# A change to a kernel

A Trainium2 kernel in raw Bass. Each change is traced through the code before it is run; then its result is given, and at the end why.

## The inputs

From the reference program:

~~~python
kernel_name = 'mk_adaln_d1_jaxref_r8_9ac680'
_drawn_inputs = setup_inputs
def setup_inputs(seed: int=0):
    np.random.seed(seed)
    _w = jnp.asarray
    def _L0_attn_setup():
        import jax, jax.numpy as jnp
        import numpy as np
        B, S, D = (1, 512, 128)
        H, W = (16, 64)
        HD = D // H
        key = jax.random.key(seed)
        k1, k2, k3 = jax.random.split(key, 3)
        x = jax.random.normal(k1, (B, S, D), dtype=jnp.float32)
        w_qkv = jax.random.normal(k2, (D, 3 * D), dtype=jnp.float32) * 0.02
        w_out = jax.random.normal(k3, (D, D), dtype=jnp.float32) * 0.02
        return {'x': x, 'w_qkv': w_qkv, 'w_out': w_out}
    _L0_attn_in = _L0_attn_setup()
    def _L0_ffn_setup():
        import jax, jax.numpy as jnp
        import numpy as np
        DIM = 128
        HID = 352
        E = 8
        TOPK = 2
        B, S = (4, 128)
        key = jax.random.key(seed)
        k_x, k_g, k1, k2, k3 = jax.random.split(key, 5)
        scale_d = 1.0 / np.sqrt(DIM)
        scale_h = 1.0 / np.sqrt(HID)
        return {'x': jax.random.normal(k_x, (B, S, DIM), dtype=jnp.float32), 'Wg': jax.random.normal(k_g, (E, DIM), dtype=jnp.float32) * scale_d, 'W1': jax.random.normal(k1, (E, HID, DIM), dtype=jnp.float32) * scale_d, 'W3': jax.random.normal(k3, (E, HID, DIM), dtype=jnp.float32) * scale_d, 'W2': jax.random.normal(k2, (E, DIM, HID), dtype=jnp.float32) * scale_h}
    _L0_ffn_in = _L0_ffn_setup()
    _L0_c = _w((lambda *s: np.random.randn(*s).astype(np.float32) * 0.05)(8, 128))
    _L0_wmod = _w((lambda *s: np.random.randn(*s).astype(np.float32) * 0.05)(128, 6 * 128) * 128 ** (-0.5))
    _d = {'L0_attn_x': _L0_attn_in['x'], 'L0_attn_w_qkv': _L0_attn_in['w_qkv'], 'L0_attn_w_out': _L0_attn_in['w_out'], 'L0_ffn_Wg': _L0_ffn_in['Wg'], 'L0_ffn_W1': _L0_ffn_in['W1'], 'L0_ffn_W3': _L0_ffn_in['W3'], 'L0_ffn_W2': _L0_ffn_in['W2'], 'L0_c': _L0_c, 'L0_wmod': _L0_wmod}
    _x0 = _d['L0_attn_x']
    _d['L0_attn_x'] = jax.random.normal(jax.random.fold_in(jax.random.key(seed), 1), (8, 256, 128), dtype=_x0.dtype)
    del _x0
    return _d
def setup_inputs(seed=0):
    import zlib
    import numpy as np
    out = dict(_drawn_inputs(seed))
    spreads = {}
    factors = {'L0_attn_w_qkv': 8.0, 'L0_attn_w_out': 8.0}
    for name, (base, spread) in spreads.items():
        noise = np.random.default_rng([zlib.crc32(name.encode()), seed]).standard_normal(out[name].shape)
        drawn = base * np.exp(spread * noise) if base else spread * noise
        out[name] = jnp.asarray(drawn.astype(out[name].dtype))
    for name, factor in factors.items():
        out[name] = (out[name] * factor).astype(out[name].dtype)
    return out
~~~

## The kernel

This version passes the check below. Parts that the changes do not touch are left out, as marked.

~~~python
from contextlib import ExitStack
import concourse.bass as bass
from concourse import mybir
F32 = mybir.dt.float32
BF16 = mybir.dt.bfloat16
I32 = mybir.dt.int32
U32 = mybir.dt.uint32
ALU = mybir.AluOpType
ACT = mybir.ActivationFunctionType
AX_X = mybir.AxisListType.X
P = 128
B, S, D = 8, 256, 128
H, W = 16, 64
HD = D // H
E, TOPK, HID = 8, 2, 352
EPS = 1e-5
NT = B * S // P
TOKENS = B * S
REGION = TOKENS + P
N_ROWS = E * REGION + P
N_SLOTS = -(-(TOPK * TOKENS // P + E - 1) // 4) * 4
COUNTED = B - 3
N_EARLY = (COUNTED * TOPK * S - E * (P - 1)) // P
N_LATE = N_SLOTS - N_EARLY
# ... lines 25 to 28 left out
HIDP = 384
KT = HIDP // P
WE = 2 * HID + KT * D
# ... lines 32 to 35 left out
G = 2 * B
# ... lines 37 to 40 left out
def _columns(table, names):
    at = 0
    for name, n in names:
        table[name] = (at, at + n)
        at += n
    return at
N_CF = _columns(CF, [("ident", P), ("headmask", H), ("iota8", E), ("base8", E), ("tokid", 2 * NT),
                     ("padrow", PAY), ("half", NT)])
N_CR = _columns(CR, [("steps", E * NT), ("tri8", E * E), ("slot", N_LATE * E), ("region", E), ("fours", N_LATE // 4)])
N_CB = _columns(CB, [("ident", P), ("before", P), ("ones", P), ("region", E), ("late", 4 * W), ("none", 4 * W)])
CB_USED = CB["late"][0] + W
def build(nc, x, c_t, wqkv, wout, wmod, wg_t, we, cf, cr, cb, out):
    routed = nc.dram_tensor("routed", [N_ROWS, PAY], F32, kind="Internal").ap()
    ranked = nc.dram_tensor("ranked", [TOPK * TOKENS, D], F32, kind="Internal").ap()
    mod_rows = nc.dram_tensor("mod_rows", [B, 4 * D], F32, kind="Internal").ap()
    with ExitStack() as ctx:
        def sb(name, shape, dt=F32):
            return ctx.enter_context(nc.sbuf_tensor(name, shape, dt))
        def sem(name):
            return ctx.enter_context(nc.semaphore(name))
        pairs = [ctx.enter_context(nc.psum_tensor(f"pair{i}", [P, 1024], F32)) for i in range(4)]
        bank = [pairs[i // 2][:, (i % 2) * 512:(i % 2) * 512 + 512] for i in range(8)]
        X, Y, Z = pairs[0], pairs[1], pairs[2]
# ... lines 64 to 71 stand in the diff
        ct_sb = sb("ct_sb", [P, B])
        wqkv_sb = sb("wqkv_sb", [P, 3 * D])
        wout_sb = sb("wout_sb", [P, D])
        wmod_sb = sb("wmod_sb", [P, 6 * D])
        wg_sb = sb("wg_sb", [P, E])
        we_sb = sb("we_sb", [P, E * WE])
        silu_c = sb("silu_c", [P, B])
        warm = sb("warm", [P, 1])
        idle = sb("idle", [P, 512], BF16)
        mod_t = sb("mod_t", [P, 2 * B])
        mod_s = sb("mod_s", [B, 4 * D])
        mod_a = sb("mod_a", [B, 2, D])
        mod_b = sb("mod_b", [B, 2, D])
        mod_bc = sb("mod_bc", [P, B * 4 * D])
        quadmask = sb("quadmask", [P, 4])
        perm_o = sb("perm_o", [P, RCOLS])
        x_all = sb("x_all", [P, NT, D])
        stats = sb("stats", [P, NT, 6])
        mv = sb("mv", [P, NT * 2])
# ... lines 91 to 120 left out
        hot_2 = sb("hot_2", [P, E], BF16)
# ... lines 122 to 124 left out
        ends = sb("ends", [1, E])
# ... lines 126 to 140 left out
        table = sb("table", [1, 2 * N_SLOTS + E + 1], I32)
# ... lines 142 to 144 left out
        act1 = [sb(f"act1_{i}", [P, HID]) for i in range(2)]
        gated = [sb(f"gated{i}", [P, HIDP]) for i in range(2)]
# ... lines 147 to 163 left out
        ident, ident_b, headmask = cf_("ident"), cb_("ident"), cf_("headmask")
# ... lines 165 to 198 left out
        max_y = sem("max_y")
# ... lines 200 to 204 left out
        exp_x = sem("exp_x")
# ... lines 206 to 223 left out
        on_ready = sem("on_ready")
# ... lines 225 to 231 left out
        var2_ready = sem("var2_ready")
        rstd2_ready = sem("rstd2_ready")
        centred_ready = sem("centred_ready")
        h2_ready = sem("h2_ready")
        pay_ready = sem("pay_ready")
        h2t_done = sem("h2t_done")
        h2t_copied = sem("h2t_copied")
        gate_done = sem("gate_done")
        sc8_ready = sem("sc8_ready")
        top8_ready = sem("top8_ready")
        ix8_ready = sem("ix8_ready")
        hot1_ready = sem("hot1_ready")
        hot_ready = sem("hot_ready")
        hot2_ready = sem("hot2_ready")
        prefix_done = sem("prefix_done")
        junk_ready = sem("junk_ready")
        rows_ready = sem("rows_ready")
        scattered = [sem(f"scattered{i}") for i in range(2)]
        dve_link = sem("dve_link")
# ... lines 251 to 256 stand in the diff
        xt_loaded = [sem(f"xt_loaded{i}") for i in range(4)]
        xt_done = sem("xt_done")
        xt_copied = sem("xt_copied")
        ix_ready = sem("ix_ready")
        h1_done = sem("h1_done")
        h3_done = sem("h3_done")
        act1_ready = sem("act1_ready")
        gated_ready = sem("gated_ready")
        gt_done = sem("gt_done")
        gt_copied = sem("gt_copied")
        ye_done = sem("ye_done")
        ye_copied = sem("ye_copied")
        y_out = [sem(f"y_out{i}") for i in range(4)]
        fin_in = [sem(f"fin_in{i}") for i in range(PARTS)]
        ex_ready = sem("ex_ready")
        w_ready = sem("w_ready")
        weighted = sem("weighted")
        summed = sem("summed")
        gated_part = [sem(f"gated_part{i}") for i in range(PARTS)]
# ... lines 276 to 288 left out
        def late_fours(eng):
            eng.wait_ge(fours_ready, 1)
            return eng.value_load(table[0:1, 2 * N_SLOTS + E:2 * N_SLOTS + E + 1],
                                  min_val=(TOPK * TOKENS // P - N_EARLY) // 4, max_val=N_LATE // 4)
        WARM = (8, 5)
        def pad(eng, e, done):
            row = eng.value_load(table[0:1, 2 * N_SLOTS + e:2 * N_SLOTS + e + 1], min_val=0, max_val=N_ROWS - P)
            eng.dma_start(routed[bass.ds(row, P), :], cf_("padrow")).then_inc(done, 16)
        ACT_PADS = (5, 6, 7)
        STAGES = (("x", 2), ("h", 1), ("t", 0), ("y", -1))
        LOOPED = N_EARLY - 3
        STRAIGHT = LOOPED + 4
        def over_slots(eng, step, aside=None):
            aside = aside or (lambda i, at: None)
            for s in range(-2, STRAIGHT):
                if s == STRAIGHT - 1:
                    n = late_fours(eng)
                step(s, s % 4, [c for c, d in STAGES if s + d >= 0], lambda at: aside(s + 2, at))
# ... lines 307 to 311 left out
        def after(s, n):
            return not isinstance(s, int) or s >= n
        @block.sync
        def _(sp):
            xv = x.rearrange("b (a p) d -> p (b a) d", p=P)
            sp.dma_start(x_all[:, 0:2, :], xv[:, 0:2, :]).then_inc(ld_x0, 16)
            sp.dma_start(ct_sb[:, :], c_t).then_inc(ld_c, 16)
            sp.dma_start(wmod_sb[:, 0:2 * D], wmod[:, 0:2 * D]).then_inc(ld_c, 16)
            sp.dma_start(cf_sb[:, :], cf).then_inc(ld_x0, 16)
            sp.dma_start(wqkv_sb[:, :], wqkv).then_inc(ld_w, 16)
            sp.dma_start(wmod_sb[:, 2 * D:6 * D], wmod[:, 2 * D:6 * D]).then_inc(ld_m, 16)
            sp.dma_start(cb_sb[:, :], cb[:, 0:CB_USED]).then_inc(ld_b, 16)
            sp.dma_start(x_all[:, 2:NT, :], xv[:, 2:NT, :]).then_inc(ld_x, 16)
            wv = wout.rearrange("(j r e) n -> r j e n", j=4, r=2)
            for r in range(2):
                sp.dma_start(wout_sb[64 * r:64 * r + 64, :], wv[r]).then_inc(ld_o, 16)
            sp.dma_start(wg_sb[:, :], wg_t).then_inc(ld_o, 16)
            sp.dma_start(cr_sb[:, :], cr).then_inc(ld_o, 16)
            sp.wait_ge(mod_done, 1)
            sp.dma_start(mod_rows, mod_s[:, :]).then_inc(mod_out, 16)
            sp.wait_ge(mod_out, 16)
            sp.dma_start(mod_bc[:, :], mod_rows.rearrange("b n -> (b n)").partition_broadcast(P)).then_inc(mod_in, 16)
            sp.dma_start(we_sb[:, :], we).then_inc(ld_e, 16)
            def load(s, r):
                if after(s, 4):
                    sp.wait_ge(xt_done, s - 3)
                    sp.wait_ge(ix_ready, s - 3)
                row = sp.value_load(table[0:1, bass.ds(s, 1)], min_val=0, max_val=N_ROWS - P)
                sp.dma_start(xt_in[r][:, :], routed[bass.ds(row, P), :]).then_inc(xt_loaded[r], 16)
# ... lines 341 to 352 stand in the diff
                sp.wait_ge(r, 16 + 64 * (B // 2))
            n_fours = late_fours(sp)
            with sp.Fori(N_EARLY // 4, n_fours + N_EARLY // 4) as k:
                for r in range(4):
                    load(k * 4 + r, r)
            for r in range(4):
                sp.wait_ge(y_out[r], n_fours * 16 + 4 * N_EARLY)
            rv = ranked.rearrange("(t p k) d -> p t (k d)", k=TOPK, p=P)
            for i in range(PARTS):
                part = slice(PART * i, PART * (i + 1))
                sp.dma_start(fin_y[:, part, :, :].rearrange("p t k d -> p t (k d)"),
                             rv[:, part, :]).then_inc(fin_in[i], 16)
            ov = out.rearrange("b (a p) d -> p (b a) d", p=P)
            for i in range(PARTS):
                part = slice(PART * i, PART * (i + 1))
                sp.wait_ge(part_done[i], 1)
                sp.dma_start(ov[:, part, :], fin_b[:, part, :]).then_inc(fin_out, 16)
            sp.wait_ge(fin_out, 16 * PARTS)
        @block.tensor
        def _(pe):
            mm = pe.matmul
            def warm_up(n):
                for _ in range(n):
                    mm(bank[2], idle[:, 0:P], idle[:, :], start=True, stop=True)
            def norm_t(b):
                pe.wait_ge(normed_ready, b + 1)
                pe.transpose(M0[:, 0:P], normed[:, 0, :], ident)
                pe.transpose(M0[:, P:2 * P], normed[:, 1, :], ident).then_inc(nt_done, 1)
# ... lines 381 to 389 left out
            def scores(g):
                b, pair = g // 2, g % 2
                par = b % 2
                if g >= 2:
                    pe.wait_ge(exp_x, g - 1)
                if g >= 1:
                    pe.wait_ge(max_y, g)
# ... lines 397 to 420 left out
            def scores_t(g):
# ... lines 422 to 424 left out
                if g + 1 < G:
                    pe.wait_ge(max_x, g + 2)
                if g >= 1:
                    pe.wait_ge(exp_x, g)
                    pe.wait_ge(exp_z, g)
                    pe.wait_ge(o_copied, g)
                if pair == 0 and b >= 2:
                    pe.wait_ge(h2t_copied, b - 1)
# ... lines 433 to 475 left out
            def on_transpose(e, m):
                pe.wait_ge(on_ready, e + 1)
                for p in range(2):
                    last = pe.transpose(m[:, p * P:(p + 1) * P], o_n[:, p, :], ident)
                last.then_inc(ont_done, 1)
# ... lines 481 to 487 left out
            def h2_transpose(e, m):
                pe.wait_ge(h2_ready, e + 1)
                for p in range(2):
                    last = pe.transpose(m[:, p * P:(p + 1) * P], pay[e % 2][:, p, 0, 0:D], ident)
                last.then_inc(h2t_done, 1)
            GATE_AT, PREFIX_AT = 4 * RCOLS, 2 * P
            def gate(e, m):
                pe.wait_ge(h2t_copied, e + 1)
                for p in range(2):
                    at = GATE_AT + p * E
                    last = mm(m[:, at:at + E], h2_t[:, p, :], wg_sb[:, :], start=True, stop=True,
                              skip_group_check=True)
                last.then_inc(gate_done, 1)
            def prefix(e, m):
                pe.wait_ge(hot_ready, e + 1)
                for p in range(2):
                    at = m[:, PREFIX_AT + p * E:PREFIX_AT + (p + 1) * E]
                    mm(at, cb_("before"), hot_b[:, p, :], start=True, stop=False, skip_group_check=True)
                    if p:
                        mm(at, ones_b, hot_b[:, 0, :], start=False, stop=False, skip_group_check=True)
                    last = mm(at, ones_b, hot_sum[:, :], start=False, stop=True, skip_group_check=True)
                last.then_inc(prefix_done, 1)
            def count(m):
                mm(m[:, 0:E], ones_b, hot_sum[:, :], start=True, stop=True).then_inc(count_done, 1)
            def period0(b):
                if b < B:
                    scores(2 * b + 1)
                if b >= 2:
                    pe.wait_ge(exp_z, 2 * b)
                    h2_transpose(b - 2, Z1)
                if b + 1 < B:
                    project_qk(b + 1)
                if b >= 1:
                    pv(2 * b - 1)
                if b + 1 < B:
                    pe.wait_ge(negt_ready, 2 * b + 1)
                    project_v()
                if b < B:
                    scores_t(2 * b)
                if b == B - 1:
                    pe.wait_ge(rows_ready, COUNTED)
                    count(M1)
                if b + 1 < B:
                    pe.wait_ge(k_copied, b + 2)
                if b >= 2:
                    pe.wait_ge(x2_ready, b - 1)
                    gate(b - 2, M0)
                if b >= 1:
                    output_t(b - 1)
                if b < B:
                    if b + 1 < B:
                        pe.wait_ge(v_copied, b + 2)
                    else:
                        pe.wait_ge(count_read, 1)
                    neg_max_t(2 * b + 1)
            def period1(b):
                if b + 1 < B:
                    scores(2 * b + 2)
                if b >= 1:
                    pe.wait_ge(exp_z, 2 * b + 1)
                    on_transpose(b - 1, Z1)
                pv(2 * b)
                if b >= 2:
                    pe.wait_ge(sc8_ready, b - 1)
                    prefix(b - 2, M0)
# ... lines 553 to 566 left out
            pe.wait_ge(silu_done, 1)
            mm(Z0[:, 0:B], wmod_sb[:, D:2 * D], silu_c[:, :], start=True, stop=True)
            mm(Z0[:, B:2 * B], wmod_sb[:, 0:D], silu_c[:, :], start=True, stop=True).then_inc(mod_t_mm, 1)
            warm_up(WARM[1])
            pe.wait_ge(ld_x0, 32)
            norm_t(0)
            pe.wait_ge(ld_m, 16)
            mm(Z1[0:B, :], silu_c[:, :], wmod_sb[:, 2 * D:6 * D], start=True, stop=True).then_inc(mod_mm, 1)
            pe.wait_ge(ld_w, 16)
            project_qk(0)
            project_v()
            pe.wait_ge(ld_b, 16)
            scores(0)
            norm_t(1)
            pe.wait_ge(v_copied, 1)
            neg_max_t(0)
            pe.wait_ge(mod_t_ready, 1)
            pe.wait_ge(mod_done, 1)
            pe.wait_ge(ld_o, 64)
# ... lines 586 to 592 stand in the diff
            def weights(q, at, n):
                w = pe.snap(w_at[q], min_val=0, max_val=(E - 1) * WE)
                return we_sb[:, bass.ds(w + at, n)]
            def step(s, r, stages, aside):
                if "h" in stages:
                    n = (r + 1) % 2
                    pe.wait_ge(xt_copied, s + 2)
                    mm(H1_BANK[n][:, 0:HID], x_t[n][:, :], weights((r + 1) % 4, 0, HID), start=True,
# ... lines 601 to 606 stand in the diff
                        pe.wait_ge(table_ready, 2)
                    pe.reg_load(w_at[q], table[0:1, bass.ds(s + (2 + N_SLOTS), 1)])
# ... lines 609 to 620 stand in the diff
                    if after(s, 2):
                        pe.wait_ge(ye_copied, s - 1)
                    for k in range(KT):
                        last = mm(Y_BANK[:, 0:D], gated_t[n][:, k * P:(k + 1) * P],
                                  weights((r - 1) % 4, 2 * HID + k * D, D), start=(k == 0), stop=(k == KT - 1))
# ... lines 626 to 665 stand in the diff
                mm(at, ones_b, hot_2[:, :], start=False, stop=True, skip_group_check=True).then_inc(count_done, 1)
            over_slots(pe, step, aside)
        @block.scalar
        def _(act):
            act.wait_ge(ld_c, 32)
            act.activation(silu_c[:, :], ct_sb[:, :], ACT.Silu).then_inc(silu_done, 1)
            act.activation(warm[:, :], ct_sb[:, 0:1], ACT.Exp)
            def modulate(b):
                act.wait_ge(nt_done, b + 1)
                if b >= 1:
                    act.wait_ge(v_done, b)
                act.activation(h_t[:, W:WIN], M0[:, 0:S], ACT.Identity, bias=mod_t[:, B + b:B + b + 1],
                               scale=mod_t[:, b:b + 1]).then_inc(ht_ready, 1)
            def copy_qk(b):
                k_to = k_sb[b % 2]
                act.wait_ge(qk_done, b + 1)
                if b >= 1:
                    act.wait_ge(qm_ready, b)
                act.activation(q_sb[:, :], M0[:, 0:S], ACT.Copy, scale=float(HD) ** -0.5).then_inc(q_copied, 1)
# ... lines 685 to 690 left out
            def exp_to(g, half):
                src, done = (X, exp_x) if half == 0 else (Z, exp_z)
                act.wait_ge(f_done, g + 1)
                act.activation(pt[:, 2 * half:2 * half + 2, :].rearrange("p j k -> p (j k)"), src[:, :],
                               ACT.Exp).then_inc(done, 1)
# ... lines 696 to 703 left out
            def copy_on_t(e, m):
                act.wait_ge(ont_done, e + 1)
                act.copy(on_t[:, :, :].rearrange("p a d -> p (a d)"), m[:, 0:2 * P]).then_inc(ont_copied, 1)
            def copy_pay(e):
                act.wait_ge(h2_ready, e + 1)
                act.copy(pay[e % 2][:, :, 1, 0:D], pay[e % 2][:, :, 0, 0:D]).then_inc(pay_ready, 1)
            def copy_h2t(e, m):
                act.wait_ge(h2t_done, e + 1)
                act.copy(h2_t[:, :, :].rearrange("p a d -> p (a d)"), m[:, 0:2 * P]).then_inc(h2t_copied, 1)
            def period0(b):
                if b >= 2:
                    copy_h2t(b - 2, Z1)
                if b + 1 < B:
                    copy_qk(b + 1)
                if b >= 1:
                    copy_output(2 * b - 1)
                if b + 1 < B:
                    copy_v(b + 1)
                if b < B:
                    exp_to(2 * b, 0)
                    copy_neg_max(2 * b + 1)
                    exp_to(2 * b, 1)
            def period1(b):
                if b >= 1:
                    copy_on_t(b - 1, Z1)
                copy_output(2 * b)
                if b >= 2:
                    copy_pay(b - 2)
# ... lines 732 to 738 stand in the diff
            act.wait_ge(zeroed, 1)
            act.wait_ge(lanes_zeroed, 6)
            act.wait_ge(ld_x0, 32)
            modulate(0)
            copy_qk(0)
            copy_v(0)
            modulate(1)
            copy_neg_max(0)
# ... lines 747 to 760 stand in the diff
                        act.wait_ge(h3_done, s + 1)
                    act.copy(x_t[r % 2][:, :], XT_BANK[:, 0:P]).then_inc(xt_copied, 1)
                if "y" in stages:
                    q = (r - 1) % 4
                    act.wait_ge(ye_done, s)
# ... lines 766 to 785 stand in the diff
            act.wait_ge(w_ready, 1)
            for i in range(PARTS):
                act.wait_ge(fin_in[i], 16)
                for t in range(PART * i, PART * (i + 1)):
                    last = act.activation(fin_b[:, t, :], fin_y[:, t, 1, :], ACT.Copy, scale=w_lo[:, t:t + 1])
                last.then_inc(weighted, 1)
        @block.vector
        def _(dve):
            links = [0]
            def link(ins):
                links[0] += 1
                ins.then_inc(dve_link, 1)
                dve.wait_ge(dve_link, links[0])
            dve.memset(idle[:, :], 0.0).then_inc(idle_ready, 1)
            dve.memset(h_t[:, 0:W], 0.0)
            dve.memset(nd[:, :, :, :].rearrange("p s j i -> p (s j i)"), 0.0)
            for i in range(2):
                last = dve.memset(gated[i][:, HID:HIDP], 0.0)
            last.then_inc(zeroed, 1)
# ... lines 805 to 822 left out
            def neg_max(g):
# ... lines 824 to 826 left out
                for half, (src, done) in enumerate(((X, max_x), (Y, max_y))):
# ... lines 828 to 830 left out
                dve.wait_ge(max_y, g + 1)
# ... lines 832 to 836 left out
            def divide_output(e):
# ... lines 838 to 841 left out
                dve.tensor_tensor(o_n[:, :, :].rearrange("p a (r g d) -> p (a r) g d", r=2, g=8),
                                  rv[:, :, 0:64].rearrange("p x (g d) -> p x g d", g=8),
                                  rden[:, :, :].unsqueeze(3).to_broadcast([P, 4, 8, HD]),
                                  ALU.mult).then_inc(on_ready, 1)
# ... lines 846 to 862 left out
            def centre_2(e):
                for p in range(2):
                    last = dve.scalar_tensor_tensor(out=centred[:, p, :], in0=x_tile(e * 2 + p), scalar=mv2[:, p, 0:1],
                                                    in1=mod(e, 1), op0=ALU.subtract, op1=ALU.mult)
                last.then_inc(centred_ready, 1)
# ... lines 868 to 880 left out
            def choose_experts(e, m):
                dve.wait_ge(gate_done, e + 1)
                dve.tensor_copy(sc8[:, :, :].rearrange("p a e -> p (a e)"),
                                m[:, GATE_AT:GATE_AT + 2 * E]).then_inc(sc8_ready, 1)
                dve.wait_ge(sc8_ready, e + 1)
# ... lines 886 to 899 left out
                dve.wait_ge(hot_ready, e + 1)
                dve.tensor_tensor(hot_2[:, :], hot_b[:, 0, :], hot_b[:, 1, :], ALU.add).then_inc(hot2_ready, 1)
            def place_rows(e, m):
                dve.wait_ge(prefix_done, e + 1)
                dve.tensor_tensor(junk[:, :, :, :], hot[:, :, :, :],
                                  m[:, PREFIX_AT:PREFIX_AT + 2 * E].rearrange("p (a e) -> p a e", a=2).unsqueeze(2)
                                  .to_broadcast([P, 2, TOPK, E]), ALU.mult).then_inc(junk_ready, 1)
            def choose_rows(e):
                dve.wait_ge(hot2_ready, e + 1)
                dve.tensor_tensor(hot_sum[:, :], hot_sum[:, :], hot_2[:, :], ALU.add)
                dve.wait_ge(junk_ready, e + 1)
                with nc.allow_low_precision(reason="one term of a sum is not zero, and whole"):
                    dve.tensor_reduce(row_u[e % 2][:, :], junk[:, :, :, :].rearrange("p a k e -> p (a k) e"), AX_X,
                                      ALU.add).then_inc(rows_ready, 1)
            def read_counts(m, n):
                dve.wait_ge(count_done, n)
                dve.tensor_copy(ends[:, :], m[0:1, 0:E]).then_inc(count_read, 1)
            def table_tiles(early):
# ... lines 918 to 925 stand in the diff
                if not early:
                    link(dve.tensor_tensor(tiles_e[:, :], tiles_e[:, :], used[:, 0:E], ALU.subtract))
            def table_sums(early):
                link(dve.tensor_tensor(cum_m[:, :, :], cr_("tri8").rearrange("p (e f) -> p e f", e=E),
                                       tiles_e[:, :].unsqueeze(1).to_broadcast([1, E, E]), ALU.mult))
                dve.tensor_tensor(jump[:, :], cr_("region") if early else hop[:, :], tiles_e[:, :], ALU.subtract)
                link(dve.tensor_reduce(cum_e[:, :], cum_m[:, :, :], AX_X, ALU.add))
            def table_passed(n):
                slots = cr_("slot").rearrange("p (s e) -> p s e", e=E)[:, 0:n, :]
                link(dve.tensor_tensor(ge[:, 0:n, :], slots, cum_e[:, :].unsqueeze(1).to_broadcast([1, n, E]), ALU.is_ge))
                dve.tensor_reduce(slot_e[:, 0:n], ge[:, 0:n, :], AX_X, ALU.add)
                link(dve.tensor_tensor(ge_t[:, 0:n, :], ge[:, 0:n, :], jump[:, :].unsqueeze(1).to_broadcast([1, n, E]),
                                       ALU.mult))
            def table_rows(n, first):
                link(dve.tensor_reduce(slot_t[:, 0:n], ge_t[:, 0:n, :], AX_X, ALU.add))
                dve.tensor_scalar(slot_e[:, 0:n], slot_e[:, 0:n], float(E - 1), None, ALU.min)
                slots = cr_("slot").rearrange("p (s e) -> p s e", e=E)[:, 0:n, 0]
                link(dve.scalar_tensor_tensor(out=slot_t[:, 0:n], in0=slot_t[:, 0:n], scalar=used[:, 0:1], in1=slots,
                                              op0=ALU.add, op1=ALU.add))
                dve.tensor_scalar(table[:, N_SLOTS + first:N_SLOTS + first + n], slot_e[:, 0:n], float(WE), None, ALU.mult)
                dve.tensor_scalar(table[:, first:first + n], slot_t[:, 0:n], float(E * REGION // P), float(P),
                                  ALU.min, ALU.mult).then_inc(table_ready, 1)
            def table_used():
                link(dve.tensor_scalar(taken[:, 1:], cum_e[:, :], float(N_EARLY), None, ALU.min))
# ... lines 950 to 985 left out
            def period0(b):
                if b < B:
                    neg_max(2 * b + 1)
                if b == B - 1:
                    read_counts(M1, 1)
                if b >= 1:
                    divide_output(b - 1)
                if b >= 2:
                    choose_experts(b - 2, M0)
                if b == 0:
                    norm_stats(4, 4)
                if b == 1:
                    norm_stats(12, 4)
                if b + 2 < B:
                    norm(b + 2, 3 if b < 2 else 4 if b < 4 else 5)
            def period1(b):
# ... lines 1002 to 1005 left out
                    dve.wait_ge(mod_in, 16)
                if b == B - 1:
                    table_tiles(True)
                    table_sums(True)
                    table_passed(N_EARLY)
                    table_rows(N_EARLY, 0)
                if b >= 1:
                    add_residual(b - 1, M0)
                if b >= 2:
                    place_rows(b - 2, M0)
                if b >= 1:
                    stats_2(b - 1)
                if b >= 2:
                    choose_rows(b - 2)
                if b >= 1:
                    aggregate_2(b - 1)
                    variance_2(b - 1)
                    centre_2(b - 1)
                    modulate_2(b - 1)
# ... lines 1025 to 1031 stand in the diff
                dve.wait_ge(ex_ready, 2)
                link(dve.tensor_scalar(exd[:, :], ex[:, :], 1.0, None, ALU.add))
                link(dve.reciprocal(w_hi[:, :], exd[:, :]))
# ... lines 1035 to 1040 stand in the diff
                        add_residual(B - 1, XT_BANK)
                        place_rows(B - 2, XT_BANK)
                    if at == "b":
                        stats_2(B - 1)
                        choose_rows(B - 2)
                    if at == "c":
# ... lines 1047 to 1075 stand in the diff
            def step(s, r, stages, aside):
                aside("a")
                if "h" in stages:
                    n = (r + 1) % 2
                    dve.wait_ge(h3_done, s + 2)
                    dve.wait_ge(act1_ready, s + 2)
                    if after(s, 1):
                        dve.wait_ge(gt_done, s)
                    dve.tensor_tensor(gated[n][:, 0:HID], H3_BANK[n][:, 0:HID], act1[n][:, :],
                                      ALU.mult).then_inc(gated_ready, 1)
                aside("b")
                if "h" in stages:
                    q = (r + 1) % 4
                    dve.wait_ge(xt_loaded[q], (s + 1 - q) * 4 + 16)
                    if after(s, 3):
                        dve.wait_ge(y_out[q], (s + 1 - q) * 4)
                    dve.tensor_copy(ix_u[q][:, :], xt_in[q][:, D:D + 1]).then_inc(ix_ready, 1)
                if "t" in stages:
                    dve.wait_ge(gt_done, s + 1)
                    if after(s, 2):
                        dve.wait_ge(ye_done, s - 1)
                    dve.tensor_copy(gated_t[r % 2][:, :], GT_BANK[r % 2][:, 0:HIDP]).then_inc(gt_copied, 1)
                aside("c")
            over_slots(dve, step, aside)
# ... lines 1100 to 1110 left out
        def _(pool):
# ... lines 1112 to 1145 left out
            def rows_chosen(e):
                pool.wait_ge(rows_ready, e + 1)
                pool.wait_ge(pay_ready, e + 1)
            def scatter_tile(e, p):
                for k in range(TOPK):
                    at = bass.IndirectOffsetOnAxis(ap=row_u[e % 2][:, 2 * p + k:2 * p + k + 1], axis=0)
                    pool.indirect_dma_start(routed[:, :], at, pay[e % 2][:, p, k, :], None).then_inc(scattered[e % 2], 16)
            pool.wait_ge(ld_x0, 32)
            inv_std(1, 0, 2)
            block4 = ident.rearrange("p (j k d) -> p j k d", j=4, k=4)
# ... lines 1156 to 1167 left out
            for b in range(B):
                if b + 1 < B:
                    mask_k(b + 1, 4)
                if b >= 3:
                    pool.wait_ge(pv_done, 2 * b)
                    scatter_tile(b - 3, 1)
                if b + 1 < B:
                    mask_q(b + 1)
                if b == 0:
                    inv_std(4, 8, 4)
                    pool.wait_ge(mod_in, 16)
                if b == 1:
                    inv_std(5, 12, 4)
                if b >= 1:
                    inv_std2(b - 1)
                if b >= 2:
                    rows_chosen(b - 2)
                    scatter_tile(b - 2, 0)
                gate_wout(b)
            pool.wait_ge(pv_done, G)
            scatter_tile(B - 3, 1)
            inv_std2(B - 1)
            def store(s, q):
                pool.reg_add(slots, slots, 1)
                pool.wait_ge(ld_x0, 32)
                pool.wait_ge(ye_copied, slots)
                pool.wait_ge(ix_ready, slots)
# ... lines 1195 to 1212 stand in the diff
                    store(k * 4 + q, q)
            for i in POOL_PARTS:
                pool.wait_ge(summed, i + 1)
                finish_part(pool, i)
def constants():
    import numpy as np
    f = np.zeros((P, N_CF), np.float32)
    put = lambda name, a: f.__setitem__((slice(None), slice(*CF[name])), np.broadcast_to(a, (P, CF[name][1] - CF[name][0])))
    row = np.arange(P)[:, None]
    put("ident", np.eye(P))
    put("headmask", row // HD == np.arange(H))
    put("iota8", np.arange(E))
    put("base8", np.arange(E) * REGION)
    put("tokid", (np.arange(2 * NT) // 2 * P + row) * TOPK + np.arange(2 * NT) % 2)
    put("padrow", np.where(np.arange(PAY) == D, OUT_OF_RANGE, 0.0))
    put("half", -0.5)
    v = np.zeros((1, N_CR), np.float32)
    put = lambda name, a: v.__setitem__((slice(None), slice(*CR[name])), a)
    put("steps", np.tile(np.arange(NT) * P, E))
# ... lines 1232 to 1237 left out
    put("ident", np.eye(P))
# ... lines 1239 to 1245 left out
def kernel(L0_attn_x, L0_attn_w_qkv, L0_attn_w_out, L0_ffn_Wg, L0_ffn_W1, L0_ffn_W3, L0_ffn_W2, L0_c, L0_wmod):
# ... lines 1247 to 1253 left out
    w2t[:, :HID] = w2.transpose(0, 2, 1)
    w2t = w2t.reshape(E, KT, P, D).transpose(2, 0, 1, 3).reshape(P, E, KT * D)
# ... lines 1256 to 1267 left out
~~~

## The check

Each version is built for the chip and then run in the instruction-level simulator with its race detector on. The run must end, and the outputs must be finite and agree with the reference within bounds. A version can fail by a data race, a semaphore race, a deadlock, NaN or inf, wrong values, a read of memory that it has not written, or a refusal by the build. The simulator fills memory that was never written with NaN and refuses most reads of bytes that still belong to an earlier tile.

## Change 1, to the kernel above

~~~diff
--- before.py
+++ after.py
@@ -64,8 +64,8 @@
         Z0, Z1, M0, M1 = bank[4], bank[5], bank[6], bank[7]
         S_BANKS = (bank[0], bank[1], bank[2], bank[3])
         F_BANKS = (bank[0], bank[1], bank[4], bank[5])
-        XT_BANK, H1_BANK, H3_BANK = bank[0], bank[1:3], bank[3:5]
-        GT_BANK, Y_BANK = (bank[5], bank[7]), bank[6]
+        XT_BANK, H1_BANK, H3_BANK = bank[2], (bank[3], bank[0]), (bank[7], bank[1])
+        GT_BANK, Y_BANK = (bank[5], bank[4]), bank[6]
         cf_sb = sb("cf_sb", [P, N_CF])
         cr_sb = sb("cr_sb", [1, N_CR])
         cb_sb = sb("cb_sb", [P, CB_USED], BF16)
@@ -251,6 +251,7 @@
         count_done = sem("count_done")
         count_read = sem("count_read")
         table_ready = sem("table_ready")
+        ends_ready = sem("ends_ready")
         fours_counted = sem("fours_counted")
         fours_ready = sem("fours_ready")
         padded = [sem(f"padded{i}") for i in range(2)]
@@ -341,12 +342,14 @@
             sp.wait_ge(table_ready, 1)
             for r in range(2):
                 sp.wait_ge(scattered[r], 16 + 64 * ((COUNTED + 1 - r) // 2))
-            for s in range(N_EARLY):
+            for s in range(N_EARLY - 1):
                 load(s, s % 4)
-            sp.wait_ge(table_ready, 2)
+            sp.wait_ge(ends_ready, 1)
             sp_pads = [e for e in range(E) if e not in ACT_PADS]
             for e in sp_pads:
                 pad(sp, e, padded[0])
+            load(N_EARLY - 1, (N_EARLY - 1) % 4)
+            sp.wait_ge(table_ready, 2)
             sp.wait_ge(padded[0], 16 * len(sp_pads))
             sp.wait_ge(padded[1], 16 * len(ACT_PADS))
             for r in scattered:
@@ -586,7 +589,6 @@
             for b in range(B):
                 period0(b)
                 period1(b)
-            period0(B)
             pe.wait_ge(ld_e, 16)
             pe.wait_ge(table_ready, 1)
             w_at = [pe.alloc_register(f"w_at{q}") for q in range(4)]
@@ -601,6 +603,13 @@
                        stop=True).then_inc(h1_done, 1)
                     mm(H3_BANK[n][:, 0:HID], x_t[n][:, :], weights((r + 1) % 4, HID, HID), start=True,
                        stop=True).then_inc(h3_done, 1)
+                aside("mid")
+                if "t" in stages:
+                    pe.wait_ge(gated_ready, s + 1)
+                    for k in range(KT):
+                        last = pe.transpose(GT_BANK[r % 2][:, k * P:(k + 1) * P],
+                                            gated[r % 2][:, k * P:(k + 1) * P], ident)
+                    last.then_inc(gt_done, 1)
                 if "x" in stages:
                     q = (r + 2) % 4
                     if isinstance(s, int) and s + 2 == N_EARLY:
@@ -609,12 +618,6 @@
                     pe.wait_ge(xt_loaded[q], (s + 2 - q) * 4 + 16)
                     aside("before x")
                     pe.transpose(XT_BANK[:, 0:P], xt_in[q][:, 0:D], ident).then_inc(xt_done, 1)
-                if "t" in stages:
-                    pe.wait_ge(gated_ready, s + 1)
-                    for k in range(KT):
-                        last = pe.transpose(GT_BANK[r % 2][:, k * P:(k + 1) * P],
-                                            gated[r % 2][:, k * P:(k + 1) * P], ident)
-                    last.then_inc(gt_done, 1)
                 if "y" in stages:
                     n = (r - 1) % 2
                     pe.wait_ge(gt_copied, s)
@@ -626,40 +629,39 @@
                     last.then_inc(ye_done, 1)
                 aside("end")
             def aside(i, at):
+                if at == "mid":
+                    if i == 2:
+                        on_transpose(B - 1, XT_BANK)
+                    if i == 5:
+                        gate(B - 1, XT_BANK)
+                    if i == 6:
+                        prefix(B - 1, XT_BANK)
+                        pe.wait_ge(rows_ready, B - 1)
+                        pe.wait_ge(hot2_ready, B)
+                        count_all(XT_BANK)
                 if at == "before x":
                     if i == 0:
-                        pe.wait_ge(exp_x, G)
-                        pe.wait_ge(h2t_copied, B - 1)
-                        pe.wait_ge(on_ready, B)
-                        pe.wait_ge(sc8_ready, B - 1)
+                        pe.wait_ge(max_y, G)
                     if i == 2:
                         pe.wait_ge(ont_copied, B)
                     if i == 3:
                         pe.wait_ge(x2_ready, B)
                         pe.wait_ge(junk_ready, B - 1)
+                    if i == 5:
+                        pe.wait_ge(sc8_ready, B)
                     if i == 6:
-                        pe.wait_ge(h2t_copied, B)
-                    if i == 7:
-                        pe.wait_ge(sc8_ready, B)
-                    if i == 9:
                         pe.wait_ge(junk_ready, B)
                         pe.wait_ge(count_read, 2)
                 if at == "end":
-                    if i in (1, 2, 5, 6, 8):
+                    if i == 1:
+                        period0(B)
+                    if i in (2, 4):
                         pe.wait_ge(xt_copied, i + 1)
-                    if i == 1:
-                        on_transpose(B - 1, XT_BANK)
                     if i == 2:
                         prefix(B - 2, XT_BANK)
                         out_project(B - 1, XT_BANK)
-                    if i == 5:
+                    if i == 4:
                         h2_transpose(B - 1, XT_BANK)
-                    if i == 6:
-                        gate(B - 1, XT_BANK)
-                    if i == 8:
-                        prefix(B - 1, XT_BANK)
-                        pe.wait_ge(rows_ready, B - 1)
-                        count_all(XT_BANK)
             def count_all(m):
                 at = m[:, 0:E]
                 mm(at, ones_b, hot_sum[:, :], start=True, stop=False, skip_group_check=True)
@@ -732,7 +734,8 @@
                 exp_to(2 * b + 1, 0)
                 if b + 1 < B:
                     copy_neg_max(2 * b + 2)
-                exp_to(2 * b + 1, 1)
+                if b + 1 < B:
+                    exp_to(2 * b + 1, 1)
                 if b + 2 < B:
                     modulate(b + 2)
             act.wait_ge(mod_t_ready, 1)
@@ -747,14 +750,16 @@
             for b in range(B):
                 period0(b)
                 period1(b)
-            period0(B)
+            def silu_h1(s, r):
+                n = (r + 1) % 2
+                act.wait_ge(h1_done, s + 2)
+                if after(s, 1):
+                    act.wait_ge(gated_ready, s)
+                act.activation(act1[n][:, :], H1_BANK[n][:, 0:HID], ACT.Silu).then_inc(act1_ready, 1)
             def step(s, r, stages, aside):
-                if "h" in stages:
-                    n = (r + 1) % 2
-                    act.wait_ge(h1_done, s + 2)
-                    if after(s, 1):
-                        act.wait_ge(gated_ready, s)
-                    act.activation(act1[n][:, :], H1_BANK[n][:, 0:HID], ACT.Silu).then_inc(act1_ready, 1)
+                if "h" in stages and after(s, 0):
+                    silu_h1(s, r)
+                aside("mid")
                 if "x" in stages:
                     act.wait_ge(xt_done, s + 3)
                     if after(s, 0):
@@ -766,20 +771,25 @@
                     if after(s, 5):
                         act.wait_ge(y_out[q], (s - 1 - q) * 4)
                     act.copy(y_sb[q][:, :], Y_BANK[:, 0:D]).then_inc(ye_copied, 1)
-                aside("a")
+                aside("end")
             def aside(i, at):
-                if i == 0:
-                    copy_pay(B - 2)
-                if i == 1:
-                    copy_on_t(B - 1, XT_BANK)
-                if i == 4:
-                    copy_pay(B - 1)
-                if i == 5:
-                    copy_h2t(B - 1, XT_BANK)
-                if i == 11:
-                    act.wait_ge(table_ready, 2)
-                    for e in ACT_PADS:
-                        pad(act, e, padded[1])
+                if at == "mid":
+                    if i == 2:
+                        copy_on_t(B - 1, XT_BANK)
+                if at == "end":
+                    if i == 0:
+                        exp_to(G - 1, 1)
+                    if i == 1:
+                        period0(B)
+                        silu_h1(-1, 3)
+                        copy_pay(B - 2)
+                    if i == 4:
+                        copy_h2t(B - 1, XT_BANK)
+                        copy_pay(B - 1)
+                    if 7 <= i < 7 + len(ACT_PADS):
+                        if i == 7:
+                            act.wait_ge(ends_ready, 1)
+                        pad(act, ACT_PADS[i - 7], padded[1])
             over_slots(act, step, aside)
             act.wait_ge(ex_ready, 1)
             act.activation(ex[:, :], exd[:, :], ACT.Exp).then_inc(ex_ready, 1)
@@ -918,8 +928,6 @@
                 dve.wait_ge(count_read, 1 if early else 2)
                 link(dve.scalar_tensor_tensor(out=n_e[:, :], in0=ends[:, :], scalar=float(P - 1) if early else 0.0,
                                               in1=cf_("base8", 1), op0=ALU.subtract, op1=ALU.subtract))
-                if not early:
-                    dve.tensor_copy(table[:, 2 * N_SLOTS:2 * N_SLOTS + E], ends[:, :])
                 link(dve.tensor_tensor(cmp_e[:, :, :], n_e[:, :].unsqueeze(2).to_broadcast([1, E, NT]),
                                        cr_("steps").rearrange("p (e j) -> p e j", e=E), ALU.is_gt))
                 link(dve.tensor_reduce(tiles_e[:, :], cmp_e[:, :, :], AX_X, ALU.add))
@@ -1025,7 +1033,6 @@
             for b in range(B):
                 period0(b)
                 period1(b)
-            period0(B)
             def difference():
                 dve.tensor_tensor(exd[:, :], top_v[:, :, 1], top_v[:, :, 0], ALU.subtract).then_inc(ex_ready, 1)
             def rank_weights():
@@ -1035,6 +1042,7 @@
                 dve.tensor_tensor(w_lo[:, :], ex[:, :], w_hi[:, :], ALU.mult).then_inc(w_ready, 1)
             def aside(i, at):
                 if i == 1 and at == "c":
+                    period0(B)
                     table_used()
                 if i == 3:
                     if at == "a":
@@ -1047,29 +1055,31 @@
                         aggregate_2(B - 1)
                         variance_2(B - 1)
                 if i == 4:
+                    if at == "a":
+                        centre_2(B - 1)
                     if at == "b":
-                        centre_2(B - 1)
-                    if at == "c":
                         modulate_2(B - 1)
-                if i == 7 and at == "a":
+                if i == 5 and at == "b":
                     choose_experts(B - 1, XT_BANK)
-                if i == 9:
-                    if at == "a":
+                if i == 6:
+                    if at == "b":
                         read_counts(XT_BANK, 2)
                         place_rows(B - 1, XT_BANK)
-                    if at == "b":
+                        dve.wait_ge(count_read, 2)
+                        dve.tensor_copy(table[:, 2 * N_SLOTS:2 * N_SLOTS + E], ends[:, :]).then_inc(ends_ready, 1)
+                    if at == "c":
                         choose_rows(B - 1)
                         table_tiles(False)
-                    if at == "c":
+                if i == 7:
+                    if at == "a":
                         table_sums(False)
-                if i == 10:
-                    if at == "a":
+                    if at == "b":
                         table_passed(N_LATE)
                     if at == "c":
                         table_rows(N_LATE, N_EARLY)
                         link(dve.tensor_scalar(begun[:, :], cr_("fours"), cum_e[:, E - 1:E], None, ALU.is_lt))
                         dve.tensor_reduce(fours[:, :], begun[:, :], AX_X, ALU.add).then_inc(fours_counted, 1)
-                if i == 11 and at == "c":
+                if i == 8 and at == "a":
                     dve.wait_ge(fours_counted, 1)
                     dve.tensor_copy(table[:, 2 * N_SLOTS + E:], fours[:, :]).then_inc(fours_ready, 1)
                     difference()
@@ -1195,18 +1205,17 @@
                 pool.indirect_dma_start(ranked[:, :], bass.IndirectOffsetOnAxis(ap=ix_u[q][:, 0:1], axis=0),
                                         y_sb[q][:, :], None, bounds_check=TOPK * TOKENS - 1,
                                         oob_is_err=False).then_inc(y_out[q], 16)
-            store(0, 0)
             rows_chosen(B - 2)
             scatter_tile(B - 2, 0)
+            store(0, 0)
+            scatter_tile(B - 2, 1)
             store(1, 1)
-            scatter_tile(B - 2, 1)
-            for s in range(2, 6):
-                store(s, s % 4)
+            store(2, 2)
             rows_chosen(B - 1)
             scatter_tile(B - 1, 0)
-            store(6, 2)
+            store(3, 3)
             scatter_tile(B - 1, 1)
-            for s in range(7, 12):
+            for s in range(4, 12):
                 store(s, s % 4)
             with pool.Fori(3, late_fours(pool) + N_EARLY // 4) as k:
                 for q in range(4):
~~~

### Trace

1. The hunks in order.
- Banks: XT 0→2; H1 (1,2)→(3,0); H3 (3,4)→(7,1); GT (5,7)→(5,4); Y stays 6.
- New semaphore `ends_ready`.
- Sync: loads 0..10, wait `ends_ready`, pads, load 11, then `table_ready` 2.
- PE: `period0(B)` moves to the end of i=1, "t" goes before "x", asides are re-timed, and four waits at i=0 become `max_y` G.
- ACT: `exp_to(15,1)` moves to i=0 end; `period0(B)`, `silu_h1(-1,3)`, `copy_pay(6)` to i=1 end; pads to i=7..9.
- DVE: `ends` is copied to `table[80:88]` at i=6; `period0(B)` moves to i=1 "c"; the batch 7 work moves earlier.
- Pool: scatters move ahead of stores.

2. Constants. N_EARLY = (2560-1016)//128 = 12, N_SLOTS = 40, N_LATE = 28, STRAIGHT = 13. Straight trips run s = -2..12, with i = s+2 = 0..14.

3. i=0. PE transposes tile 0 into bank 2. Was bank 2 still being read? Its last content is `scores(15)` in Y, read by `neg_max(15)`; `pe.wait_ge(max_y, G)` with G = 16 closes it. `F_BANKS` (0,1,4,5) excludes 2 and 3, so the later `scores_t(15)` does not touch it. ACT copies the tile (`xt_copied` 1), then runs `exp_to(15,1)`, so `exp_z` reaches 16.

4. i=1, s=-1, r=3, n=0. PE waits `xt_copied` 1 and writes H1 in bank 3 (free by `max_y` 16) and H3 in bank 7 (M1). M1's printed user is `count(M1)`, closed by `pe.wait_ge(count_read, 1)`. `neg_max_t(15)` comes after that wait and probably lands there; its copy precedes the first `xt_copied` on ACT's FIFO queue. PE then runs `period0(8)`: `h2_transpose(6,Z1)`, `pv(15)`, `gate(6,M0)`, `output_t(7)`. Could `pv(15)` overwrite the unread H3 in bank 7? The body of `pv` is left out. `scores_t(g)` waits `o_copied` g before writing banks 0,1,4,5, and `project_v` needs only `negt_ready`, which fits pv in Z0 (bank 4). `GATE_AT = 4 * RCOLS` fits `output_t` in M0. The printed lines show no clash.

5. Cycle at i=1? DVE needs `act1_ready` 1, which comes after ACT's `period0(B)`. That needs `h2t_done` 7 and pv 15 from PE, which needs `exp_z` 16 (given at i=0) and `h2_ready` 7 and `x2_ready` 7 (DVE period1(7), already issued). DVE's own `period0(B)` follows its multiply and waits for `gate_done` and the output, which PE issues without needing it. No cycle.

6. i=2, s=0, n=1. H goes to banks 0 and 1. The wait `exp_x` G was removed. Is `exp_to(15,0)` finished? ACT executes it before the tile-0 copy, and PE has waited `xt_copied` 2 and `exp_z` 16; the Trainium skill states ScalarE's queue is strict FIFO. Then `on_transpose(7, XT_BANK)`: tile 1 has left bank 2 by the `xt_copied` 2 wait in "h". It waits `on_ready` 8, supplied by DVE i=1 "c". "t" writes GT bank 5: `h2t_copied` 7 was awaited in `gate(6)`. "x" follows `ont_copied` 8, given by ACT at "mid" before its own x wait.

7. End of i=2: `xt_copied` 3, then `prefix(6)` and `out_project(7)` in bank 2. Prefix starts first and finishes before the next start flag, so clearing bits costs nothing. DVE i=3 "a" reads both. PE's x at i=3 waits `x2_ready` 8 and `junk_ready` 7.

8. i=3, s=1. GT[1] is bank 4: `exp_z` 16 has passed, and `output_t(7)` consumes the copied pv result. Y writes bank 6: `divide_output(7)` is closed by `on_ready` 8 and the gate read by `hot_ready` 7 inside `prefix(6)`, so dropping the `sc8_ready` wait is covered.

9. Ring reuse with "t" before "x". H tile s+1 overwrites tile s-1: "t" at step s-1 waited `gated_ready` s. GT tile s overwrites s-2: "y" at s-1 waited `gt_copied` s-1. XT tile s+2: "h" waited `xt_copied` s+2. Gated tile s+1: DVE waits `gt_done` s. A middle trip s=5 gives 5, 4, 7, 5; the loop keeps the same order.

10. i=4 to 6. DVE i=4 "b" gives `h2_ready` 8; PE end waits `xt_copied` 5 and transposes; ACT end copies. PE i=5 "mid" `gate(7)` waits `h2t_copied` 8; x waits `sc8_ready` 8 from DVE i=5 "b", whose multiply needs PE's h, ACT's silu and `gt_done` 3 from the trip before. PE i=6 "mid": `prefix(7)` waits `hot_ready` 8, then `rows_ready` 7, `hot2_ready` 8, `count_all`. Is `hot_sum` complete through batch 6 and unchanged? `choose_rows(6)` runs at DVE i=3, before `choose_experts(7)` at i=5. `choose_rows(7)` at i=6 "c" follows `read_counts`, which waited `count_done` 2. x waits `junk_ready` 8 and `count_read` 2, so bank 2 is free.

11. Table. DVE waits `count_read` 2 before copying `ends` to elements 80..87, with `ends_ready` on that copy. Both pad users wait `ends_ready` 1. Later DVE writes touch 12..39, 52..79 and 88 only. Pads write rows from the final end of each expert; tile 11 holds rows of the first five batches, below it; late loads wait both `padded` counts. ACT pads total 3×16 = 48, as awaited.

12. SP cycle? load 10 needs `xt_done` 7 (PE i=6) and `ix_ready` 7 (DVE i=7); `ends_ready` needs tiles up to 5 only. Tile 11 is wanted at i=11. PE's `table_ready` 2 at s=10 is met from DVE i=7 "c". ACT pads at i=9 need at most tile 9. No cycle.

13. Pool. store 0 now waits `rows_ready` 7 (DVE i=3 "b") and `pay_ready` 7 (ACT i=1). DVE first needs `y_out[0]` 16 at s=3. store 3 waits `rows_ready` 8 (DVE i=6 "c"), while DVE wants `y_out[3]` only at s=6; s=5 wants store 2, which is ahead. ACT wants `y_out[0]` at s=5. `inv_std2(7)` precedes the scatters and depends only on DVE i=3 "c".

14. ACT's `7 <= i < 7 + len(ACT_PADS)` would trouble a symbolic i. The looped call is in left-out lines 307 to 311, so it stays open.

15. Weighing: no fault found. The riskiest access is H3 of tile 0 in bank 7 held across `period0(B)`, closed as far as printed by `count_read` 1, ACT's order before `xt_copied` 1, and pv and gate lying in other banks. A pass is forecast, with residual risk in the unseen bodies.

Verdict before the run: it passes the check (chance of passing: 82 in 100).

### Result

The version passed the check. It also gave the right result on a Trainium2 chip.

## Why change 1 passed

A near version failed with a data race:

~~~text
RaceCondition: Single-core race (core 0)
READ(hot_2) without proper synchronization with prior op WRITE(hot_2) which is DVE instruction #364, but this READ is only synchronized with DVE instructions through #363.
Prior Instruction I-4498 : DVE TensorTensor wait:S[hot_ready]>=8 out=[dt.bfloat16@hot_2_set:[[8, 128], [1, 8]]] in=[dt.bfloat16@hot_b_set:[[16, 128], [1, 8]], dt.bfloat16@hot_b_set+8:[[16, 128], [1, 8]]] op=AluOpType.add  update:S[hot2_ready]++1
[cut]
~~~

From that version to this one:

~~~diff
--- before.py
+++ after.py
@@ -638,4 +638,5 @@
                         prefix(B - 1, XT_BANK)
                         pe.wait_ge(rows_ready, B - 1)
+                        pe.wait_ge(hot2_ready, B)
                         count_all(XT_BANK)
                 if at == "before x":
~~~

The place that could most easily break is `count_all(XT_BANK)`, moved from i=8 to i=6 on PE. It reads `hot_2` of the last batch in `mm(at, ones_b, hot_2[:, :], ...)`. That tile is written by DVE in `choose_experts`: `dve.tensor_tensor(hot_2[:, :], hot_b[:, 0, :], hot_b[:, 1, :], ALU.add).then_inc(hot2_ready, 1)`, after a wait on `hot_ready`. `prefix(B - 1, XT_BANK)` waits only `hot_ready` 8, the increment before that write, and `rows_ready` 7 comes from `choose_rows(B - 2)` at i=3. Neither orders the read behind the add.

The added `pe.wait_ge(hot2_ready, B)` does. The near version lacks exactly that line, and the message says the read of `hot_2` is synchronized only through DVE instruction #363 while the writer is #364, I-4498, the add that waits `hot_ready`>=8 and increments `hot2_ready`. The deciding rule is from the code and the message: a wait covers the compute instruction that increments its semaphore and, as the checker counts, earlier compute on that engine, not the next one.

Before the change `count_all` sat at the end of i=8. In that trip PE's "t" stage had already waited `gated_ready` 7, which DVE increments in its multiply at i=7, after `choose_experts(B - 1)` at i=7 "a", so the read of `hot_2` was covered without a wait of its own. At i=6 the latest `gated_ready` value that PE has waited for is 4, which comes before `choose_experts(B - 1)` at i=5 "b".

The trace in hindsight. The forecast was right. Step 10 decided it, but only in passing: it lists `hot2_ready` 8 among the waits before `count_all` and closes `hot_sum`, without saying that `hot_ready` 8 leaves the `hot_2` add uncovered. Step 15 ranked H3 in bank 7 as the riskiest access, whereas the near run shows `hot_2` was the fragile one. Steps 4 and 8 rested on left-out bodies (`pv`, `neg_max_t`, `output_t`), and step 14 left the symbolic i open. The pass settles these for the simulator, and the separate chip run gave the right result.

To carry over. When a consumer is moved to an earlier trip, check for each operand that some wait covers its own last writer; a wait on the increment just before that write, here `hot_ready`, does not cover it.
